# A change to a kernel

A Trainium2 kernel in raw Bass. Each change is traced through the code before it is run; then its result is given, and at the end why.

## The inputs

The reference program's inputs, by name, type and shape:

~~~text
x: float32 [12500, 64]
src: int32 [212500]
dst: int32 [212500]
edge_attr_64: float32 [212500, 64]
edge_type_8: int32 [212500]
L0_gnn_W1: float32 [64, 128]
L0_gnn_b1: float32 [128]
L0_gnn_gamma: float32 [128]
L0_gnn_bn_beta: float32 [128]
L0_gnn_W2: float32 [128, 64]
L0_gnn_b2: float32 [64]
L0_gnn_scale: float32 [1]
L1_gnn_W: float32 [64, 128]
L1_gnn_b: float32 [64]
L2_gnn_W: float32 [64, 64]
L2_gnn_c: float32 [1]
L3_gnn_conv_weights: float32 [8, 4, 64, 16]
L3_gnn_attn_l: float32 [8, 4, 16]
L3_gnn_attn_r: float32 [8, 4, 16]
L3_gnn_h_bias: float32 [64]
~~~

## The kernel

This version passes the check below. Parts that the changes do not touch are left out, as marked.

~~~python
from contextlib import ExitStack
import concourse.bass as bass
from concourse import mybir
F32 = mybir.dt.float32
BF16 = mybir.dt.bfloat16
I32 = mybir.dt.int32
ALU = mybir.AluOpType
ACT = mybir.ActivationFunctionType
AX = mybir.AxisListType.X
N, E, D, H = 12500, 212500, 64, 128
RELS, HEADS, DH = 8, 4, 16
P = 128
NP, NB = 125, 100
TILES = 4
W = P * TILES
SLOTS = 4
CHUNKS = SLOTS * -(-E // (SLOTS * W))
EP = CHUNKS * W
# ... lines 19 to 23 left out
EVEN = 112
# ... lines 25 to 30 left out
BLOCKS = -(-N // P)
BT = 8
RUN_BITS = 4
RUN = 1 << RUN_BITS
PARTS = 8
PC = PER // PARTS
NK = -(-(P * PC + BLOCKS * (RUN - 1)) // (P * RUN))
# ... lines 38 to 48 left out
HALVES = 2
# ... lines 50 to 57 left out
def build(nc, x, src, dst, edge_attr, edge_type, w0a, b0a, gamma, beta, w0b, b0b, scale0,
          w1, b1, w2, c2, w3, al3, ar3, b3, out):
    with ExitStack() as whole:
# ... lines 61 to 75 left out
        table1 = dram("table1", (N, D), F32)
# ... lines 77 to 80 left out
        scan0 = dram("scan0", (EP, 2 * D), F32)
        scan1 = dram("scan1", (EP, D), F32)
        scan3 = dram("scan3", (EP, 2 * D), F32)
        max_b = dram("max_b", (D, HALF), F32)
        def sb(name, shape, dt, ctx=whole):
            return ctx.enter_context(nc.sbuf_tensor(name, shape, dt))
        def counter(names, ctx):
            return [nc.alloc_semaphore(name=n) for n in names.split()]
# ... lines 89 to 97 left out
        X = sb("X", [NP, NB, D], F32)
        Hn = sb("Hn", [NP, NB, D], F32)
        T = sb("T", [NP, NB, D], F32)
        eps5 = sb("eps5", [NP, 1], F32)
# ... lines 102 to 114 left out
        def bcs(a, at, width=D):
            return a[:, :, None].broadcast_to([NP, at.stop - at.start, width])
        def nodes(a):
            return a.rearrange("(p b) f -> p b f", p=NP)
# ... lines 119 to 128 left out
        def load_indices(sp, rows, sem):
            by_step = rows.rearrange("(h c p k) -> p h c k", h=HALVES, p=P, k=TILES)
            for q in range(IDX_PIECES):
                at = slice(q * STEPS // IDX_PIECES, (q + 1) * STEPS // IDX_PIECES)
                for h in range(HALVES):
                    sp.dma_start(idx_all[:, h, at, :], by_step[:, h, at, :]).then_inc(sem, 16)
        def mark_row(c):
            return marks_g[bass.ds(c * W, W), :].rearrange("(a n) t -> a n t", a=1).broadcast_to([REL_HEADS, W, 2])
        def stepper(eng, sem):
            count = [0]
            def step(ins):
                count[0] += 1
                ins.then_inc(sem, 1)
                eng.wait_ge(sem, count[0])
            return step
        def layernorm_std(act, small, eps5, var_ready, std_ready, k=1, at=slice(0, NB)):
            act.wait_ge(var_ready, k)
            nc.scalar.activation(small[:, 1, at], small[:, 1, at], ACT.Sqrt, bias=eps5, scale=1.0 / D).then_inc(std_ready, 1)
        def layernorm_relu(dve, step, small, xin, hout, var_ready, std_ready, k=1, at=slice(0, NB)):
# ... lines 148 to 162 stand in the diff
            above_f = sb("above_f", [P, P], F32, ctx)
            bins_f = sb("bins_f", [P, BLOCKS], F32, ctx)
# ... lines 165 to 197 left out
            with nc.Block() as block:
                @block.sync
                def _(sp):
# ... lines 201 to 207 left out
                    for p0, p1 in ((0, EVEN), (EVEN, NP)):
                        sp.dma_start(X[p0:p1, :, :], nodes(x)[p0:p1]).then_inc(got_x, 16)
# ... lines 210 to 269 left out
                def _(dve):
                    chain = nc.alloc_semaphore(name="prep_step")
# ... lines 272 to 330 left out
        with nc.cleanup_on_exit(), ExitStack() as ctx:
# ... lines 332 to 336 left out
            before = sb("before", [NP, NB], F32, ctx)
            small = sb("small0", [NP, 2, NB], F32, ctx)
            gathered = counter("gathered0 gathered1 gathered2 gathered3", ctx)
            named, ran, prev_in, prev_out, normed, put, upto_ready, var_ready, std_ready = counter(
# ... lines 341 to 350 left out
            with nc.Block() as block:
# ... lines 352 to 360 left out
                def _(sp):
                    load_indices(sp, src_g, got_idx)
                    sp.wait_ge(normed, 1)
                    sp.dma_start(nodes(table0), Hn[:, :, :]).then_inc(put, 16)
# ... lines 365 to 369 left out
                    sp.wait_ge(put, 16)
# ... lines 371 to 373 left out
                def _(pool):
                    pool.memset(eps5[:, :], 1e-5).then_inc(consts, 1)
                    pool.wait_ge(consts, 1)
                    pool.iota(node_i[:, :], pattern=[[1, NB]], base=0, channel_multiplier=NB).then_inc(named, 1)
                    for b in range(NB):
                        pool.indirect_dma_start(out=rows_p[:, b, :], out_offset=None,
                                                in_=dst_i.rearrange("(r n) -> r n", n=P),
                                                in_offset=bass.IndirectOffsetOnAxis(ap=row_i[:, b:b + 1], axis=0)).then_inc(gathered[b * 4 // NB], 16)
                    for q in range(4):
                        pool.wait_ge(gathered[q], 16 * NB // 4)
                @block.vector
                def _(dve):
# ... lines 386 to 395 left out
                    for q in range(4):
                        at = slice(q * NB // 4, (q + 1) * NB // 4)
                        dve.wait_ge(gathered[q], 16 * NB // 4)
# ... lines 399 to 431 left out
        dest = sb("dest", [P, PARTS, NK], I32, sorting)
# ... lines 433 to 447 left out
        def slot_free(eng, sem, c, each=1, ago=2):
            if not (isinstance(c, int) and c < ago):
                eng.wait_ge(sem, c * each + (1 - ago) * each)
# ... lines 451 to 455 left out
        def softmax_edges(layer):
# ... lines 457 to 459 left out
            with nc.cleanup_on_exit(), ExitStack() as ctx:
# ... lines 461 to 468 left out
                if rel:
                    v_e = buf("v_e", [P, SLOTS, TILES, HALVES * REL_HEADS])
                    wide = buf("wide", [P, 2, TILES, HALVES * D])
# ... lines 472 to 496 left out
                got_mask, got_edge, got_rows, put, put_top = ([sem(f"{n}{b}") for b in range(SLOTS)] for n in (
# ... lines 498 to 507 left out
                with nc.Block() as block:
                    @block.sync
                    def _(sp):
# ... lines 511 to 515 left out
                        def load(c, b, r):
# ... lines 517 to 531 left out
                            for h in range(HALVES):
                                sp.dma_start(part_b[h * D:(h + 1) * D, b, :],
                                             row(part, c + h * STEPS).broadcast_to([D, W])).then_inc(got_mask[b], 16)
                        written_out(STEPS, (1, load))
                        for b in range(SLOTS):
                            sp.wait_ge(put[b], 32 * (STEPS // SLOTS))
# ... lines 538 to 563 left out
                    def _(dve):
# ... lines 565 to 587 left out
                        def maxima(c, b, r):
# ... lines 589 to 610 left out
                            v.tensor_tensor(ps_ex[:, :], ps_ex[:, :], top[:, q, 1:W + 1], ALU.subtract).then_inc(diffed, 1)
# ... lines 612 to 646 left out
                    def _(pe):
                        def count(c, b, r):
# ... lines 649 to 699 left out
                    def _(act):
# ... lines 701 to 728 left out
                        def store(c, b, r):
                            act.wait_ge(copied, c + 1)
                            act.sem_inc(issue, 1)
                            for h in range(HALVES):
                                act.dma_start(edge_rows(scan_out, c + h * STEPS), out_e[:, b, h, :, :]).then_inc(put[b], 16)
# ... lines 734 to 739 left out
        def mean_edges():
            with nc.cleanup_on_exit(), ExitStack() as ctx:
# ... lines 742 to 755 left out
                junk = buf("junk", [P, 4, BLOCKS + PC])
# ... lines 757 to 771 left out
                got_mask, got_rows, put = ([sem(f"{n}{b}") for b in range(SLOTS)] for n in
# ... lines 773 to 794 left out
                with nc.Block() as block:
                    @block.sync
                    def _(sp):
                        def load(c, b, r):
                            slot_free(sp, summed, c, ago=SLOTS)
                            sp.sem_inc(issue, 1)
                            for h in range(HALVES):
                                sp.dma_start(same_b[h * D:(h + 1) * D, b, :],
                                             row(same, c + h * STEPS).broadcast_to([D, W])).then_inc(got_mask[b], 16)
                        def store(c, b, r):
                            sp.wait_ge(copied, c + 1)
                            sp.sem_inc(issue, 1)
                            for h in range(HALVES):
                                sp.dma_start(edge_rows(scan1, c + h * STEPS), out_e[:, b, h, :, :]).then_inc(put[b], 16)
                        steps(sp, STEPS, (0, load), (3, store))
                        for b in range(SLOTS):
                            sp.wait_ge(put[b], 32 * (STEPS // SLOTS))
# ... lines 812 to 893 left out
                    def _(dve):
# ... lines 895 to 911 left out
                        def divide(g):
                            count = [0]
                            def step(ins):
                                count[0] += 1
                                ins.then_inc(split, 1)
                                dve.wait_ge(split, g * 5 + count[0])
# ... lines 918 to 950 left out
        def hyperbolic_edges(c_col, inv_sqrt_c):
            with nc.cleanup_on_exit(), ExitStack() as ctx:
# ... lines 953 to 983 left out
                got_near, got_rows, put = ([sem(f"{n}{b}") for b in range(SLOTS)] for n in ("got_near", "got_rows", "put"))
# ... lines 985 to 993 left out
                with nc.Block() as block:
                    @block.sync
                    def _(sp):
                        sp.dma_start(block_s[:, :], block_g.rearrange("(a n) -> a n", a=1)).then_inc(got_map, 16)
                        sp.dma_start(goes_on[:, :], goes_g.rearrange("(a n) -> a n", a=1).broadcast_to([P, NT])).then_inc(got_map, 16)
# ... lines 999 to 1063 left out
                    def _(act):
                        a = nc.scalar
                        act.wait_ge(placed, 1)
                        a.activation(ps_place[:, :].rearrange("p (k n) -> p k n", n=P),
                                     place[:, None, :].broadcast_to([P, W // P, P]), ACT.Copy).then_inc(spread, 1)
                        def square(c, b, r):
                            act.wait_ge(apart, c + 1)
                            a.activation(diff[:, :, :], diff[:, :, :], ACT.Square).then_inc(squared, 1)
                        def root(c, b, r):
                            act.wait_ge(spaced, c + 1)
                            a.activation(ratio[:, b % 2, :], ratio[:, b % 2, :], ACT.Sqrt).then_inc(rooted, 1)
# ... lines 1075 to 1084 left out
                        def store(c, b, r):
                            act.wait_ge(ran, c * BT + BT)
                            act.sem_inc(issue_a, 1)
                            act.dma_start(run_g[bass.ds(c * (P * BT), P * BT), :].rearrange("(k n) f -> n k f", k=BT),
                                          run[:, b, :, :]).then_inc(put[b], 16)
                        steps(act, CHB, (2, square), (2, root), (2, weigh), (0, move), (3, store))
                        for b in range(SLOTS):
                            act.wait_ge(put[b], 16 * len(range(b, CHB, SLOTS)))
                    @block.vector
                    def _(dve):
# ... lines 1095 to 1099 left out
                        def chain(sem, c, length):
                            count = [0]
                            def step(ins):
                                count[0] += 1
                                assert count[0] <= length
                                ins.then_inc(sem, 1)
                                dve.wait_ge(sem, c * length + count[0])
# ... lines 1107 to 1130 left out
                        def differ(c, b, r):
# ... lines 1132 to 1136 left out
                            v.tensor_tensor(by_halves(diff[:, :, :]), halves_of(ps_src, D + 1)[:, :, :, 0:D],
                                            by_halves(rows_d[:, b, :, :])[:, :, :, 0:D], ALU.subtract).then_inc(apart, 1)
# ... lines 1139 to 1148 left out
                        def ratios(c, b, r):
                            step = chain(r_step, c, 4)
                            q = ratio[:, b % 2, :]
                            dve.wait_ge(rooted, c + 1)
# ... lines 1153 to 1157 left out
                        def messages(c, b, r):
                            dve.wait_ge(weighed, c + 1)
                            v.tensor_tensor(rows_d[:, b, :, D + 1:ROW2], rows_d[:, b, :, D + 1:ROW2],
                                            weight[:, b % 2, :, None].broadcast_to([P, BT, ACC2]), ALU.mult).then_inc(messaged, 1)
                        def runs(c, b, r):
                            dve.wait_ge(multiplied, c + 1)
                            slot_free(dve, put[b], r, each=16, ago=1)
# ... lines 1165 to 1170 left out
                        steps(dve, CHB, (2, differ), (3, messages), (0, compare), (2, distances), (2, ratios), (3, runs))
        def scatter_runs(pool, sem):
            for g in range(PARTS):
# ... lines 1174 to 1184 stand in the diff
        QUARTERS = 4
        FIFTHS = 5
# ... lines 1187 to 1192 stand in the diff
            def __init__(self, ctx, name, K, M, banks_of=None):
                self.K, self.M = K, M
                self.banks = -(-GROUP * M // 512)
                self.wide = self.banks > 1
                self.n = NB if self.wide else GROUPS
                self.per = 1 if self.wide else GROUP
                if banks_of:
                    self.ps_t, self.ps_y = banks_of.ps_t[0:K, :, :], banks_of.ps_y
                else:
                    self.ps_t = ctx.enter_context(nc.psum_tensor(f"{name}_ps_t", [K, 2, 512], F32))
                    self.ps_y = ctx.enter_context(nc.psum_tensor(f"{name}_ps_y", [NP, 2, 2 if self.wide else 1, 512], F32))
                self.rows_t = sb(f"{name}_rows_t", [K, 2, GROUP, NP], F32, ctx)
                self.turned, self.moved, self.multiplied, self.taken = counter(
                    f"{name}_turned {name}_moved {name}_multiplied {name}_taken", ctx)
            def pe(self, pe, rows, weights, lo=0, hi=None, ring=NB):
                hi = hi or self.n
# ... lines 1209 to 1246 left out
        def finish_softmax():
            with nc.cleanup_on_exit(), ExitStack() as ctx:
                big = sb("big", [P, NB * P], F32, ctx)
                UT = 7680
                ut = sb("ut", [P, UT], F32, ctx)
                G = big[0:NP, :].rearrange("p (b f) -> p b f", b=NB)
                Y = big[:, 0:N]
                small = sb("small2", [NP, 4, NB], F32, ctx)
# ... lines 1255 to 1257 left out
                b2row = sb("b2row", [NP, D], F32, ctx)
# ... lines 1259 to 1263 left out
                gathered = counter("n0_gathered0 n0_gathered1 n0_gathered2 n0_gathered3 n0_gathered4", ctx)
                y_sums = sb("y_sums", [H, GROUPS], F32, ctx)
                got_w, ran, sq_ready, rooted, u_ready, turned, moved, hidden, biased, mean_ready, var_done, \
                    std_in, std_out, scaled, relued, z_ready, z_taken, var_ready, std_ready, normed, put, a_step = counter(
# ... lines 1268 to 1271 left out
                def spare(parts, n, m):
                    at, space[0] = space[0], space[0] + n * m
                    assert space[0] <= UT
                    return ut[0:parts, at:at + n * m].rearrange("p (n m) -> p n m", n=n)
                upto = spare(P, PARTS, BLOCKS)
                padded_i = sb("padded_i", [P, 2, HOT], I32, ctx)
# ... lines 1278 to 1289 stand in the diff
                hollow = spare(P, 1, BLOCKS)[:, 0, :]
                final_i = sb("final_i", [P, BLOCKS], I32, ctx)
                tile_no = sb("tile_no", [MAP, 2, 16], F32, ctx)
                row_no = sb("row_no", [P, 1], F32, ctx)
                reached = spare(MAP, 16, BLOCKS)
                block_t = sb("block_t", [MAP, 2, 16], F32, ctx)
# ... lines 1296 to 1308 stand in the diff
                        sp.dma_start(w_a[:, :], w0a).then_inc(got_w, 16)
                        sp.dma_start(w_b[:, :], w0b).then_inc(got_w, 16)
                        for j, a in enumerate((b0a, gamma, beta)):
                            sp.dma_start(cols[:, j:j + 1], col(a)).then_inc(got_w, 16)
                        sp.dma_start(b2row[:, :], spread_row(b0b, NP)).then_inc(got_w, 16)
                        sp.dma_start(scale_c[:, :], spread_row(scale0, NP)).then_inc(got_w, 16)
                        sp.wait_ge(laid_out, 1)
                        sp.dma_start(block_g.rearrange("(p i) -> p i", i=16), block_n[:, :]).then_inc(put_map, 16)
                        sp.dma_start(goes_g.rearrange("(p i) -> p i", i=16), goes_t[:, :]).then_inc(put_map, 16)
                        sp.dma_start(final_g.rearrange("(b n) -> n b", n=P), final_i[:, :],
                                     allow_slow_non_contiguous=True).then_inc(put_map, 16)
# ... lines 1320 to 1327 stand in the diff
                                  allow_small_or_imprecise_dtypes=True).then_inc(named, 1)
                        pool.iota(tile_no[:, 1, :], pattern=[[1, 16]], base=-1, channel_multiplier=16,
                                  allow_small_or_imprecise_dtypes=True).then_inc(named, 1)
                        pool.iota(row_no[:, :], pattern=[[1, 1]], base=0, channel_multiplier=1,
                                  allow_small_or_imprecise_dtypes=True).then_inc(named, 1)
                        pool.iota(run_no[:, :], pattern=[[P, NK]], base=0, channel_multiplier=1,
# ... lines 1334 to 1350 stand in the diff
                        dve.wait_ge(prefixed, 1)
                        step(v.tensor_scalar(padded_i[:, :, :], ps_y[:, :, 0:HOT], float(RUN - 1), None, ALU.add))
# ... lines 1353 to 1357 left out
                        step(v.tensor_tensor(begin[:, :, :], upto[:, :, :], padded[:, :, :], ALU.subtract))
                        step(v.tensor_tensor(begin[:, 1:PARTS, :], begin[:, 1:PARTS, :],
                                             upto[:, 0:PARTS - 1, last:BLOCKS].broadcast_to([P, PARTS - 1, BLOCKS]), ALU.subtract))
                        step(v.tensor_tensor(flat_b(base), ps_before[:, :, 0:HOT], flat_b(begin), ALU.add))
                        step(v.reduce_sum(ends[:, :], padded[:, :, :].rearrange("p g b -> p b g"), AX))
                        step(v.tensor_scalar(tiles_i[:, :], ends[:, :], float(P - 1), None, ALU.add))
                        step(v.tensor_scalar(tiles_i[:, :], tiles_i[:, :], 7, None, ALU.logical_shift_right))
                        step(v.tensor_copy(tiles_f[:, :], tiles_i[:, :]))
                        step(v.tensor_tensor_scan(out=ends[:, :], data0=tiles_f[:, :], data1=tiles_f[:, :], initial=0.0,
# ... lines 1367 to 1377 left out
                        step(v.tensor_scalar(floor[:, :, 0:BLOCKS], begin[:, :, :], 1.0 / RUN, None, ALU.mult))
                        step(v.tensor_tensor(floor[:, :, BLOCKS:BLOCKS + 1], begin[:, :, last:BLOCKS], padded[:, :, last:BLOCKS], ALU.add))
                        step(v.tensor_scalar(floor[:, :, BLOCKS:BLOCKS + 1], floor[:, :, BLOCKS:BLOCKS + 1], 1.0 / RUN, None, ALU.mult))
                        per = PARTS // 2
# ... lines 1382 to 1384 left out
                        step(v.tensor_scalar(hollow[:, :], ends[:, :], -1.0, float(NT + 1), ALU.mult, ALU.add))
                        step(v.tensor_tensor(hollow[:, :], hollow[:, :], tiles_f[:, :], ALU.mult))
                        step(v.scalar_tensor_tensor(hollow[:, :], ends[:, :], -1.0, hollow[:, :], ALU.add, ALU.add))
                        step(v.tensor_scalar(final_i[:, :], hollow[:, :], float(P), row_no[:, :], ALU.mult, ALU.add))
                        for j in range(2):
                            step(v.tensor_tensor(reached[:, :, :], tile_no[:, j, :][:, :, None].broadcast_to([MAP, 16, BLOCKS]),
                                                 ends[0:MAP, None, :].broadcast_to([MAP, 16, BLOCKS]), ALU.is_ge))
                            step(v.reduce_sum(block_t[:, j, :], reached[:, :, :], AX))
# ... lines 1393 to 1414 stand in the diff
                            step(v.tensor_tensor(t, msg, msg, ALU.mult))
                            step(v.reduce_sum(m2[:, at], t, AX))
                            dve.sem_inc(sq_ready, 1)
                            dve.wait_ge(rooted, q + 1)
                            step(v.tensor_scalar(m2[:, at], m2[:, at], 1e-12, None, ALU.max))
                            step(v.reciprocal(inv[:, at], m2[:, at]))
                            step(v.tensor_tensor(inv[:, at], inv[:, at], f2[:, at], ALU.mult))
                            step(v.tensor_scalar(inv[:, at], inv[:, at], scale_c[:, :], None, ALU.mult))
# ... lines 1423 to 1448 stand in the diff
                        for t in range(2):
                            nc.tensor.matmul(ps_before[:, t, 0:HOT], above_b[:, :], count_b[:, t, :], start=True, stop=True)
                            mm = nc.tensor.matmul(ps_y[:, t, 0:HOT], ones_p[:, :], count_b[:, t, :], start=True, stop=True)
                        mm.then_inc(prefixed, 1)
# ... lines 1453 to 1460 stand in the diff
                                    mm = nc.tensor.transpose(ps_t[:, g % 2, k * NP:(k + 1) * NP], T[:, g * GROUP + k, :],
                                                             ident[0:NP, 0:NP])
                                mm.then_inc(turned, 1)
                            if g >= 1:
                                h = g - 1
                                pe.wait_ge(moved, h + 1)
                                if h >= 2:
# ... lines 1468 to 1474 stand in the diff
                            for z in range(z0, z1):
                                mm = nc.tensor.matmul(ps_z[:, g % 2, (z - z0) * D:(z - z0 + 1) * D],
                                                      Y[:, z * NP:(z + 1) * NP], w_b[:, :], start=True, stop=True)
                            mm.then_inc(z_ready, 1)
# ... lines 1479 to 1490 stand in the diff
                                h = g - 1
                                act.wait_ge(hidden, h + 1)
# ... lines 1493 to 1495 left out
                        for h in range(2):
                            a.activation(ut[:, 0:N // 2], Y[:, h * N // 2:(h + 1) * N // 2], ACT.Square, bias=cols[:, 3:4],
                                         accum_out=cols[:, 4 + 3 * h:5 + 3 * h]).then_inc(var_done, 1)
                            act.wait_ge(var_done, h + 1)
                        a.activation(cols[:, 7:8], cols[:, 7:8], ACT.Identity, bias=eps_h[:, :], scale=1.0 / N).then_inc(var_done, 1)
                        act.wait_ge(var_done, 3)
# ... lines 1502 to 1512 stand in the diff
            step(v.tensor_scalar(yc, y, -0.9, 0.9, ALU.max, ALU.min))
            dve.sem_inc(sem_in, 1)
# ... lines 1515 to 1521 left out
            step(v.tensor_tensor(l1, l1, l2, ALU.subtract))
            step(v.tensor_scalar(l1, l1, 0.5, None, ALU.mult))
            step(v.tensor_scalar(q, q, 0.03, None, ALU.is_lt))
            step(v.tensor_tensor(out_f, out_f, l1, ALU.subtract))
# ... lines 1526 to 1529 left out
        def logarithms(act, sem_in, sem_out, k, s, at=slice(0, NB)):
# ... lines 1531 to 1533 left out
        def norms(dve, step, src_rows, out_n, sem_in, sem_out, k, at=slice(0, NB)):
# ... lines 1535 to 1544 left out
        def finish_mean():
            with nc.cleanup_on_exit(), ExitStack() as ctx:
# ... lines 1547 to 1553 left out
                table_p = sb("table2_s", [P, NB, ROW2], F32, ctx)
                table = table_p[0:NP, :, :]
# ... lines 1556 to 1558 left out
                gathered = counter("n1_gathered0 n1_gathered1 n1_gathered2 n1_gathered3 n1_gathered4", ctx)
                got_w, ran, agg_ready, w_turned, w_moved, var_ready, std_ready, ask_root, root, ask_tanh, \
                    tanhed, ask_log, logged, p_ready, put, tabled, c_ready, c_root, scattered = counter(
# ... lines 1562 to 1564 left out
                EACH = GROUPS // FIFTHS
                halves = [slice(h * NB // 2, (h + 1) * NB // 2) for h in range(2)]
                with nc.Block() as block:
                    @block.sync
                    def _(sp):
# ... lines 1570 to 1573 left out
                        for h, at in enumerate(halves):
                            sp.wait_ge(tabled, h + 1)
                            sp.dma_start(nodes(table2[0:N, :])[:, at, :], table[:, at, :]).then_inc(put, 16)
# ... lines 1577 to 1583 stand in the diff
                        pool.wait_ge(scattered, 16 * PARTS * NK)
                    @block.tensor
                    def _(pe):
# ... lines 1587 to 1589 left out
                        for q in range(FIFTHS + 1):
                            if q < FIFTHS:
# ... lines 1592 to 1597 left out
                    def _(act):
# ... lines 1599 to 1602 left out
                        a.activation(c_cols[:, 1:2], c_cols[:, 0:1], ACT.Sqrt).then_inc(c_root, 1)
                        def roots(k, tile):
                            act.wait_ge(ask_root, k)
                            a.activation(tile, tile, ACT.Sqrt).then_inc(root, 1)
# ... lines 1607 to 1634 left out
                    def _(dve):
# ... lines 1636 to 1648 left out
                        def aggregate(q):
                            at, here = fifth(q), fifth(q % 2)
                            step(v.tensor_copy(G[:, here, D:2 * D], Hn[:, at, :]))
                            dve.wait_ge(gathered[q], 16 * FIFTH)
# ... lines 1653 to 1686 left out
                        for h, at in enumerate(halves):
                            q, g = table[:, at, 0:D], table[:, at, D + 2:ROW2]
                            f1, f2, t1, n1, k_ = s1[:, at], s2[:, at], tmp[:, at], tn[:, at], k1[:, at]
# ... lines 1690 to 1696 left out
                            dve.wait_ge(tanhed, FIFTHS + h + 1)
# ... lines 1698 to 1713 left out
        def finish_hyperbolic():
            with nc.cleanup_on_exit(), ExitStack() as ctx:
# ... lines 1716 to 1726 left out
                got_w, ran, var_ready, std_ready, ask_root, root, ask_tanh, tanhed, ask_exp, exped, h_ready, got_final = counter(
                    "n2_got_w n2_ran n2_var_ready n2_std_ready n2_ask_root n2_root n2_ask_tanh n2_tanhed "
                    "n2_ask_exp n2_exped n2_h n2_got_final", ctx)
                put = counter("n2_put0 n2_put1 n2_put2 n2_put3", ctx)
                put_v, copied, got_idx = counter("n2_putv n2_copied n2_got_idx", ctx)
                EACH = NB // QUARTERS
                den, fac, tmp, zn, th, nf = (s[:, j, :] for j in range(4, 10))
                with nc.Block() as block:
                    @block.sync
                    def _(sp):
# ... lines 1737 to 1744 left out
                        for g in range(NB):
                            sp.wait_ge(copied, g + 1)
                            sp.dma_start(t3s[:, g, :], rows_o[:, g % DEEP, :, :].rearrange("p r f -> p (r f)")).then_inc(put[g % DEEP], 16)
                        for b in range(DEEP):
                            sp.wait_ge(put[b], 16 * NB // DEEP)
# ... lines 1750 to 1768 left out
                    def _(act):
                        a = nc.scalar
                        def power(q):
                            act.wait_ge(ask_exp, q + 1)
                            a.activation(T[:, quarter(q), :], T[:, quarter(q), :], ACT.Exp).then_inc(exped, 1)
                        def length(q):
                            act.wait_ge(ask_root, q + 1)
                            a.activation(zn[:, quarter(q)], zn[:, quarter(q)], ACT.Sqrt).then_inc(root, 1)
# ... lines 1777 to 1781 left out
                        def take(g):
                            act.wait_ge(lin3.multiplied, g + 1)
                            if g >= DEEP:
                                act.wait_ge(put[g % DEEP], 16 * (g // DEEP))
# ... lines 1786 to 1793 left out
                        for q in range(QUARTERS):
                            for g in range(q * EACH, (q + 1) * EACH):
                                at, rest = divmod(g - q * EACH, EACH // len(chain))
# ... lines 1797 to 1803 left out
                    def _(dve):
# ... lines 1805 to 1812 left out
                        for q in range(QUARTERS):
# ... lines 1814 to 1816 left out
                            f1, f2, t1, n1 = fac[:, at], nf[:, at], tmp[:, at], zn[:, at]
# ... lines 1818 to 1838 left out
        def finish_relational():
            with nc.cleanup_on_exit(), ExitStack() as ctx:
                G_p = sb("G3", [P, NB, 2 * D], F32, ctx)
                G = G_p[0:NP, :, :]
                b_row = sb("b3_row", [NP, D], F32, ctx)
                gathered = counter("n3_gathered0 n3_gathered1 n3_gathered2 n3_gathered3 n3_gathered4", ctx)
                got_w, ran, done, put = counter("n3_got_w n3_ran n3_done n3_put", ctx)
                with nc.Block() as block:
                    @block.sync
                    def _(sp):
                        sp.dma_start(b_row[:, :], spread_row(b3, NP)).then_inc(got_w, 16)
                        for q in range(FIFTHS):
                            sp.wait_ge(done, q + 1)
                            sp.dma_start(nodes(out)[:, fifth(q), :], X[:, fifth(q), :]).then_inc(put, 16)
# ... lines 1853 to 1859 stand in the diff
                    def _(dve):
                        v = nc.vector
                        step = stepper(dve, ran)
                        dve.wait_ge(got_w, 16)
                        step(v.tensor_tensor(X[:, :, :], X[:, :, :], b_row[:, None, :].broadcast_to([NP, NB, D]), ALU.add))
                        for q in range(FIFTHS):
                            at = fifth(q)
                            dve.wait_ge(gathered[q], 16 * FIFTH)
# ... lines 1868 to 1871 left out
                            step(v.tensor_tensor(msg, msg, has_edge[:, at][:, :, None].broadcast_to([NP, FIFTH, D]), ALU.mult))
                            step(v.tensor_tensor(X[:, at, :], X[:, at, :], msg, ALU.add))
# ... lines 1874 to 1901 left out
~~~

## The check

Each version is built for the chip and then run in the instruction-level simulator with its race detector on. The run must end, and the outputs must be finite and agree with the reference within bounds. A version can fail by a data race, a semaphore race, a deadlock, NaN or inf, wrong values, a read of memory that it has not written, or a refusal by the build. The simulator fills memory that was never written with NaN and refuses most reads of bytes that still belong to an earlier tile.

## Change 1, to the kernel above

~~~diff
--- before.py
+++ after.py
@@ -148,15 +148,13 @@
             v = nc.vector
             m, r, xa, ha, ta = small[:, 0, at], small[:, 1, at], xin[:, at, :], hout[:, at, :], T[:, at, :]
             step(v.reduce_sum(m, xa, AX))
-            step(v.tensor_scalar(m, m, 1.0 / D, None, ALU.mult))
-            step(v.tensor_tensor(ha, xa, bcs(m, at), ALU.subtract))
+            step(v.scalar_tensor_tensor(ha, bcs(m, at), -1.0 / D, xa, ALU.mult, ALU.add))
             step(v.tensor_tensor(ta, ha, ha, ALU.mult))
             step(v.reduce_sum(r, ta, AX))
             dve.sem_inc(var_ready, 1)
             dve.wait_ge(std_ready, k)
             step(v.reciprocal(r, r))
-            step(v.tensor_tensor(ha, ha, bcs(r, at), ALU.mult))
-            step(v.tensor_scalar(ha, ha, 0.0, None, ALU.max))
+            step(v.scalar_tensor_tensor(ha, ha, 0.0, bcs(r, at), ALU.max, ALU.mult))
         with nc.cleanup_on_exit(), ExitStack() as ctx:
             zeros = sb("zeros", [P, TILES * ROW2], F32, ctx)
             empty = sb("empty", [P, NT], F32, ctx)
@@ -1174,11 +1172,11 @@
                 for k in range(NK):
                     pool.indirect_dma_start(out=perm, out_offset=bass.IndirectOffsetOnAxis(ap=dest[:, g, k:k + 1], axis=0),
                                             in_=in_runs[:, g, k * RUN:(k + 1) * RUN], in_offset=None).then_inc(sem, 16)
-        def gather_last(pool, into, table, sems):
+        def gather_last(pool, into, table, sems, ends):
             for b in range(NB):
                 pool.indirect_dma_start(out=into[:, b, :], out_offset=None, in_=table,
                                         in_offset=bass.IndirectOffsetOnAxis(ap=last_edge[:, b:b + 1], axis=0)) \
-                    .then_inc(sems[b * len(sems) // NB], 16)
+                    .then_inc(sems[sum(b >= end for end in ends)], 16)
         GROUP = 4
         GROUPS = NB // GROUP
         DEEP = 4
@@ -1187,6 +1185,10 @@
         FIFTH = NB // FIFTHS
         def fifth(q):
             return slice(q * FIFTH, (q + 1) * FIFTH)
+        EQUAL = tuple(range(FIFTH, NB + 1, FIFTH))
+        UNEQUAL = (24, 48, 72, 88, 100)
+        def piece(q):
+            return slice(UNEQUAL[q - 1] if q else 0, UNEQUAL[q])
         def quarter(q):
             return slice(q * (NB // QUARTERS), (q + 1) * (NB // QUARTERS))
         class Linear:
@@ -1278,12 +1280,12 @@
                 padded = spare(P, PARTS, BLOCKS)
                 begin = spare(P, PARTS, BLOCKS)
                 goal = spare(P, PARTS, BLOCKS)
-                floor = spare(P, PARTS, BLOCKS + 1)
+                floor = sb("floor", [P, PARTS, BLOCKS + 1], F32, ctx)
                 shift_r = spare(P, PARTS, BLOCKS + 1)
-                dest_f = spare(P, PARTS, NK)
+                dest_f = sb("dest_f", [P, PARTS, NK], F32, ctx)
                 run_no = sb("run_no", [P, NK], F32, ctx)
                 trash_no = sb("trash_no", [P, PARTS], F32, ctx)
-                junk = spare(P, 2, BLOCKS + 1)
+                junk = sb("junk0", [P, 2, BLOCKS + 1], F32, ctx)
                 tiles_i = sb("tiles_i", [P, BLOCKS], I32, ctx)
                 tiles_f = spare(P, 1, BLOCKS)[:, 0, :]
                 ends = spare(P, 1, BLOCKS)[:, 0, :]
@@ -1296,13 +1298,14 @@
                 block_n = sb("block_n", [MAP, 16], I32, ctx)
                 goes_t = sb("goes_t", [MAP, 16], F32, ctx)
                 ps_before = ctx.enter_context(nc.psum_tensor("n0_ps_before", [P, 2, 512], F32))
-                prefixed, named, laid_out, put_map, sent = counter("n0_prefixed n0_named n0_laid_out n0_put_map n0_sent", ctx)
+                prefixed, named, laid_out, put_map, sent, h_squared = counter(
+                    "n0_prefixed n0_named n0_laid_out n0_put_map n0_sent n0_hsquared", ctx)
                 COLS = GROUP * NP
                 def ring(g):
                     return slice(g % DEEP * COLS, (g % DEEP + 1) * COLS)
                 ZG = 8
-                zgroups = [(z, min(z + ZG, (q + 1) * FIFTH)) for q in range(FIFTHS) for z in range(q * FIFTH, (q + 1) * FIFTH, ZG)]
-                PER_FIFTH = len(zgroups) // FIFTHS
+                zgroups = [(z, min(z + ZG, piece(q).stop), q) for q in range(FIFTHS) for z in range(piece(q).start, piece(q).stop, ZG)]
+                pieces_of_groups = {piece(q).start // GROUP: q for q in range(FIFTHS)}
                 with nc.Block() as block:
                     @block.sync
                     def _(sp):
@@ -1320,8 +1323,9 @@
                         sp.wait_ge(put_map, 48)
                         for q in range(FIFTHS):
                             sp.wait_ge(normed, q + 1)
-                            sp.dma_start(nodes(table1)[:, fifth(q), :], Hn[:, fifth(q), :]).then_inc(put, 16)
-                        sp.wait_ge(put, 16 * FIFTHS)
+                            for some in (slice(0, EVEN), slice(EVEN, NP)):
+                                sp.dma_start(nodes(table1)[some, piece(q), :], Hn[some, piece(q), :]).then_inc(put, 16)
+                        sp.wait_ge(put, 32 * FIFTHS)
                     @block.gpsimd
                     def _(pool):
                         pool.iota(tile_no[:, 0, :], pattern=[[1, 16]], base=0, channel_multiplier=16,
@@ -1334,17 +1338,15 @@
                                   allow_small_or_imprecise_dtypes=True).then_inc(named, 1)
                         pool.iota(trash_no[:, :], pattern=[[NK * P, PARTS]], base=TRASH, channel_multiplier=0,
                                   allow_small_or_imprecise_dtypes=True).then_inc(named, 1)
-                        gather_last(pool, big[:, :].rearrange("p (b f) -> p b f", b=NB), scan0, gathered)
+                        gather_last(pool, big[:, :].rearrange("p (b f) -> p b f", b=NB), scan0, gathered, UNEQUAL)
                         for q in range(FIFTHS):
-                            pool.wait_ge(gathered[q], 16 * FIFTH)
+                            pool.wait_ge(gathered[q], 16 * (piece(q).stop - piece(q).start))
                     @block.vector
                     def _(dve):
                         v = nc.vector
                         step = stepper(dve, ran)
                         m2, f2, inv = small[:, 0, :], small[:, 1, :], small[:, 2, :]
                         step(v.memset(eps_h[:, :], 1e-5))
-                        step(v.tensor_tensor(T[:, :, :], Hn[:, :, :], Hn[:, :, :], ALU.mult))
-                        step(v.reduce_sum(f2, T[:, :, :], AX))
                         def flat_b(a):
                             return a[:, :, :].rearrange("p (t j) b -> p t (j b)", t=2)
                         last = BLOCKS - 1
@@ -1393,22 +1395,24 @@
                         step(v.tensor_tensor(goes_t[:, :], block_t[:, 0, :], block_t[:, 1, :], ALU.is_equal))
                         step(v.tensor_scalar(block_n[:, :], block_t[:, 0, :], float(BLOCKS - 1), None, ALU.min))
                         dve.sem_inc(laid_out, 1)
-                        for g in range(PARTS):
-                            for k in range(NK):
-                                if g * NK + k >= 2:
-                                    dve.wait_ge(sent, g * NK + k - 1)
-                                v.scalar_tensor_tensor(junk[:, (g * NK + k) % 2, :], floor[:, g, :], run_no[:, k:k + 1],
+                        def goals(lo, hi):
+                            for at in range(lo, hi):
+                                g, k = divmod(at, NK)
+                                if at >= 2:
+                                    dve.wait_ge(sent, at - 1)
+                                v.scalar_tensor_tensor(junk[:, at % 2, :], floor[:, g, :], run_no[:, k:k + 1],
                                                        ps_before[:, g // per, (g % per) * (BLOCKS + 1):(g % per + 1) * (BLOCKS + 1)],
                                                        ALU.is_le, ALU.mult, accum_out=dest_f[:, g, k:k + 1]).then_inc(sent, 1)
-                        dve.wait_ge(sent, PARTS * NK)
-                        step(v.tensor_tensor(dest[:, :, :], dest_f[:, :, :], run_no[:, None, :].broadcast_to([P, PARTS, NK]), ALU.add))
                         dve.wait_ge(got_w, 16 * 7)
-                        step(v.tensor_tensor(X[:, :, :], X[:, :, :], b2row[:, None, :].broadcast_to([NP, NB, D]), ALU.add))
                         for q in range(FIFTHS):
-                            at = fifth(q)
-                            dve.wait_ge(gathered[q], 16 * FIFTH)
+                            at = piece(q)
+                            count = at.stop - at.start
                             den, msg, t = G[:, at, 0:D], G[:, at, D:P], T[:, at, :]
-                            wide = [NP, FIFTH, D]
+                            wide = [NP, count, D]
+                            step(v.tensor_tensor(X[:, at, :], X[:, at, :], b2row[:, None, :].broadcast_to(wide), ALU.add))
+                            dve.wait_ge(h_squared, q + 1)
+                            step(v.reduce_sum(f2[:, at], t, AX))
+                            dve.wait_ge(gathered[q], 16 * count)
                             step(v.reciprocal(den, den))
                             step(v.tensor_tensor(msg, msg, den, ALU.mult))
                             step(v.scalar_tensor_tensor(msg, msg, 1e-7, has_edge[:, at][:, :, None].broadcast_to(wide), ALU.add, ALU.mult))
@@ -1423,26 +1427,31 @@
                             step(v.tensor_tensor(t, msg, inv[:, at][:, :, None].broadcast_to(wide), ALU.mult))
                             step(v.tensor_tensor(t, t, Hn[:, at, :], ALU.add))
                             dve.sem_inc(u_ready, 1)
+                            if q < 3:
+                                goals(q * NK, (q + 1) * NK)
+                        goals(3 * NK, 5 * NK)
                         dve.wait_ge(biased, GROUPS)
                         mean, var, mult, shift = (cols[:, j:j + 1] for j in range(3, 7))
                         step(v.reduce_sum(mean, y_sums[:, :], AX))
                         step(v.tensor_scalar(mean, mean, -1.0 / N, None, ALU.mult))
                         dve.sem_inc(mean_ready, 1)
+                        goals(5 * NK, PARTS * NK)
+                        dve.wait_ge(sent, PARTS * NK)
+                        step(v.tensor_tensor(dest[:, :, :], dest_f[:, :, :], run_no[:, None, :].broadcast_to([P, PARTS, NK]), ALU.add))
                         dve.wait_ge(std_out, 1)
                         step(v.reciprocal(mult, var))
                         step(v.tensor_tensor(mult, mult, cols[:, 1:2], ALU.mult))
                         step(v.tensor_tensor(shift, mean, mult, ALU.mult))
                         step(v.tensor_tensor(shift, shift, cols[:, 2:3], ALU.add))
                         dve.sem_inc(scaled, 1)
-                        for g, (z0, z1) in enumerate(zgroups):
+                        for g, (z0, z1, q) in enumerate(zgroups):
                             dve.wait_ge(z_ready, g + 1)
                             v.tensor_tensor(X[:, z0:z1, :], X[:, z0:z1, :],
                                             ps_z[:, g % 2, 0:(z1 - z0) * D].rearrange("p (b f) -> p b f", f=D), ALU.add) \
                                 .then_inc(z_taken, 1)
-                            q, rest = divmod(g + 1, PER_FIFTH)
-                            if rest == 0:
+                            if z1 == piece(q).stop:
                                 dve.wait_ge(z_taken, g + 1)
-                                layernorm_relu(dve, step, small, X, Hn, var_ready, std_ready, q, fifth(q - 1))
+                                layernorm_relu(dve, step, small, X, Hn, var_ready, std_ready, q + 1, piece(q))
                                 dve.sem_inc(normed, 1)
                     @block.tensor
                     def _(pe):
@@ -1453,8 +1462,8 @@
                         pe.wait_ge(got_w, 16 * 7)
                         for g in range(GROUPS + 1):
                             if g < GROUPS:
-                                if g % (GROUPS // FIFTHS) == 0:
-                                    pe.wait_ge(u_ready, g * FIFTHS // GROUPS + 1)
+                                if g in pieces_of_groups:
+                                    pe.wait_ge(u_ready, pieces_of_groups[g] + 1)
                                 if g >= 2:
                                     pe.wait_ge(moved, g - 1)
                                 for k in range(GROUP):
@@ -1468,7 +1477,7 @@
                                     pe.wait_ge(biased, h - 1)
                                 nc.tensor.matmul(ps_y[:, h % 2, 0:COLS], w_a[:, :], ut[0:D, ring(h)],
                                                  start=True, stop=True).then_inc(hidden, 1)
-                        for g, (z0, z1) in enumerate(zgroups):
+                        for g, (z0, z1, q) in enumerate(zgroups):
                             pe.wait_ge(relued, g + 1)
                             if g >= 2:
                                 pe.wait_ge(z_taken, g - 1)
@@ -1479,12 +1488,14 @@
                     @block.scalar
                     def _(act):
                         a = nc.scalar
+                        for q in range(FIFTHS):
+                            a.activation(T[:, piece(q), :], Hn[:, piece(q), :], ACT.Square).then_inc(h_squared, 1)
                         for g in range(GROUPS + 1):
                             if g < GROUPS:
-                                if g % (GROUPS // FIFTHS) == 0:
-                                    q = g * FIFTHS // GROUPS
+                                if g in pieces_of_groups:
+                                    q = pieces_of_groups[g]
                                     act.wait_ge(sq_ready, q + 1)
-                                    a.activation(small[:, 0:2, fifth(q)], small[:, 0:2, fifth(q)], ACT.Sqrt).then_inc(rooted, 1)
+                                    a.activation(small[:, 0:2, piece(q)], small[:, 0:2, piece(q)], ACT.Sqrt).then_inc(rooted, 1)
                                 act.wait_ge(turned, g + 1)
                                 a.activation(ut[0:D, ring(g)], ps_t[:, g % 2, 0:COLS], ACT.Copy).then_inc(moved, 1)
                             if g >= 1:
@@ -1502,11 +1513,11 @@
                         a.activation(cols[:, 4:5], cols[:, 4:5], ACT.Sqrt, bias=cols[:, 7:8], scale=1.0 / N).then_inc(std_out, 1)
                         act.wait_ge(scaled, 1)
                         for q in range(FIFTHS + 2):
-                            for z0, z1 in zgroups[q * PER_FIFTH:(q + 1) * PER_FIFTH]:
+                            for z0, z1, _ in (each for each in zgroups if each[2] == q):
                                 a.activation(Y[:, z0 * NP:z1 * NP], Y[:, z0 * NP:z1 * NP], ACT.Relu, bias=cols[:, 6:7],
                                              scale=cols[:, 5:6]).then_inc(relued, 1)
                             if q >= 2:
-                                layernorm_std(act, small, eps5[:, :], var_ready, std_ready, q - 1, fifth(q - 2))
+                                layernorm_std(act, small, eps5[:, :], var_ready, std_ready, q - 1, piece(q - 2))
         def atanh_over(dve, step, sem_in, sem_out, k, y, norm, s, out_f, at=slice(0, NB)):
             v = nc.vector
             yc, l1, l2, q = (s[:, j, at] for j in range(4))
@@ -1577,7 +1588,7 @@
                         sp.wait_ge(put, 32)
                     @block.gpsimd
                     def _(pool):
-                        gather_last(pool, table_p[:, :, 0:D], scan1, gathered)
+                        gather_last(pool, table_p[:, :, 0:D], scan1, gathered, EQUAL)
                         scatter_runs(pool, scattered)
                         for q in range(FIFTHS):
                             pool.wait_ge(gathered[q], 16 * FIFTH)
@@ -1853,7 +1864,7 @@
                         sp.wait_ge(put, 16 * FIFTHS)
                     @block.gpsimd
                     def _(pool):
-                        gather_last(pool, G_p, scan3, gathered)
+                        gather_last(pool, G_p, scan3, gathered, EQUAL)
                         for q in range(FIFTHS):
                             pool.wait_ge(gathered[q], 16 * FIFTH)
                     @block.vector
~~~

### Trace

1. Hunks in order.
- `layernorm_relu`: a scale and a subtract become one `scalar_tensor_tensor`; a multiply and a max become another. Touches `small`, `xin`, `hout`.
- `gather_last`: new `ends` argument chooses the semaphore.
- New `EQUAL`, `UNEQUAL`, `piece`.
- `floor`, `dest_f`, `junk` leave `ut` for their own SBUF tensors.
- New semaphore `h_squared`; `zgroups` become triples; `pieces_of_groups` is added.
- sync: each table1 piece goes out as two DMAs, `put` total 32 * 5.
- gpsimd: `UNEQUAL` gathers and their final waits.
- vector: the Hn square goes to ScalarE; f2 and the X bias are done per piece; the goal loop is cut up by `goals(lo, hi)`; the `dest` add moves later.
- tensor and scalar: piece boundaries in place of fifths, and five new Square activations.
- The other two `gather_last` callers pass `EQUAL`.

2. Layernorm algebra. After `reduce_sum(m, xa)`, m holds the sum S. The new line gives S * (-1/64) + x, which is x minus the mean. Does anything printed later want m as the mean? The rest of the function reads only `ha`, `ta` and `r`, so no. The last line gives max(ha, 0) * r. r is the reciprocal of a square root taken with bias 1e-5, so it is positive and finite, and this equals max(ha * r, 0). Both outputs are SBUF, both inputs start at partition 0, and the stride-0 broadcast is an input only. Each is wrapped in `step`, so the next read waits.

3. Gather counts. Ends are (24, 48, 72, 88, 100). b=0 gives 0 true comparisons, index 0; b=23 index 0; b=24 index 1; b=71 index 2; b=72 index 3; b=88 index 4; b=99 index 4. The counts are 24, 24, 24, 16, 12, and the waits `16 * count` on vector and `16 * (piece(q).stop - piece(q).start)` on gpsimd are 384, 384, 384, 256, 192. Every wait needs the full total of its own semaphore, so no partial set of DMA increments can meet one. `EQUAL` is (20, 40, 60, 80, 100), which maps b to b // 20, matching the unchanged waits `16 * FIFTH`. `EQUAL` is assigned before either finish function is called.

4. Piece and group alignment. Starts 0, 24, 48, 72, 88 divided by GROUP=4 give keys 0, 6, 12, 18, 22. At g=6 PE waits for `u_ready` 2 and ScalarE for `sq_ready` 2; at g=22 both wait for 5. The first group of each piece is thus the first that touches it, and group 5 ends at block 24 exactly.

5. Can ScalarE at g=6 block VectorE? It waits for `sq_ready` 2, while hidden group 5 is still unbiased. VectorE reaches that increment through `h_squared`, `gathered[1]` and, after piece 0, `goals(0, NK)`, which waits only on its own `sent`. None of these depends on group 5. `biased` is waited for after every `u_ready`, so no cycle forms.

6. Y over G. Both lie in `big`. Y for group h ends at column 500(h+1); G for its blocks ends at 512(h+1). At piece 0, Y reaches 3000 while G of block 24 begins at 3072, so a later gather or reader is not hit. At the last, 12500 is below 12800. The pieces' G reads are finished before `u_ready` is raised, since `step` waits after the final add.

7. New ScalarE squares. `a.activation(T[:, piece(q), :], Hn[:, piece(q), :], ACT.Square)` waits for nothing. Could VectorE write or read T too early? In piece q it does `dve.wait_ge(h_squared, q + 1)`, then reads `t` into f2, and only later writes `msg * msg` there. The removed whole-T multiply had no other printed reader. ScalarE is a strict FIFO by the Trainium skill's TensorE page, and the five increments come from that engine alone. Hn is rewritten only in `layernorm_relu`, after `h_squared` 5. PE transposes T after `u_ready`, which follows the overwriting steps. Left-out lines 1255 to 1271 could place scratch in T.

8. f2. It is `small[:, 1, :]`, filled for `at` before `sq_ready`; ScalarE then roots `small[:, 0:2, piece(q)]`, the same columns. Piece q+1 columns are disjoint. Every column 0 to 99 is reduced before it is read.

9. Delayed goals against `ut`. PE/ScalarE now overwrite `ut[0:D, ring(g)]`, 2000 columns, during `goals`, and ScalarE later writes `ut[:, 0:N // 2]`, 6250 columns, during `goals(5 * NK, ...)`. What does a goal read? It reads `floor`, `run_no`, `ps_before`, and writes `junk`, `dest_f`. The three that had lain in `ut` are now own tensors; `run_no` already was. The shift table is read through `ps_before`, not `shift_r`. `ends`, `tiles_f`, `hollow` and `reached` are consumed before `laid_out`. So nothing late remains in `ut`, and its allocations shrink, keeping the assert.

10. `ps_before` holds two banks of its own. PE writes it only before `prefixed`; VectorE reads 4 * 99 = 396 columns per bank. PE's transposes and hidden matmuls go to `ps_t` and `ps_y`. No bank is shared with the delayed reads. PSUM is one of each instruction's tensor inputs, the other being SBUF, as VectorE permits.

11. Goal coverage. Calls cover 0..NK, NK..2NK, 2NK..3NK, 3NK..5NK, 5NK..8NK. For at=2 the wait is `sent` 1, freeing junk slot 0; the numbering runs on across calls. The last wait is 8NK before `dest` is formed, and `scatter_runs` uses `dest` only in the later block. `per` is assigned before `goals`.

12. zgroups. Pieces give 3, 3, 3, 2, 2 groups, 13 in all: (0,8) first, (72,80) tenth, (96,100) last, at most 512 columns of `ps_z`. All three engines use this list. ScalarE's loop issues relus for q=0, 1, 2, then std with k=1 for piece 0; at q=6, std k=5 for piece 4. VectorE passes `q + 1` and `piece(q)`: 1 to 5. PE waits for `z_taken` g-1 from g=2, unchanged. VectorE's `z1 == piece(q).stop` is true at groups 2, 5, 8, 10, 12.

13. X. The bias is added per piece before any z add, after `got_w` 112, and the pieces cover 100 blocks. Sync issues 2 DMAs of 16 for each of five pieces, giving 160, equal to `32 * FIFTHS`; partitions 0:112 and 112:125 cover all 125.

14. Space and names. The new tensors cost 3168 + 792 bytes plus 32 * NK per partition; `PER` is left out, and the total cannot be formed. The growth is a few KiB. Names `floor`, `dest_f`, `junk0` clash with none printed.

15. Weighing. No fault follows from the printed lines. The riskiest new access is the late `goals` reading its tables while ScalarE fills `ut`; `floor = sb("floor", ...)` and its two companions close it. The leftover risks are the SBUF total and unseen scratch. The forecast is that the version passes.

Verdict before the run: it passes the check (chance of passing: 84 in 100).

### Result

The version passed the check. It also gave the right result on a Trainium2 chip.

## Why change 1 passed

A near version failed with a data race:

~~~text
RaceCondition: Single-core race (core 0)
READ(ut) without proper synchronization with prior op WRITE(ut) which is Activation instruction #1732, but this READ is only synchronized with Activation instructions through #1731.
Prior Instruction I-22564 : ACT Activation wait:S[n0_mean]>=1 out=[dt.float32@ut_set:[[7680, 128], [1, 6250]], dt.float32@cols_set+4:[[8, 128], [1, 1]]] in=[dt.float32@big_set:[[12800, 128], [1, 6250]], dt.float32@cols_set+3:[[8, 128], [1, 1]], 1, 0] func=ActivationFunctionType.Square  update:S[n0_var]++1
[cut]
~~~

From that version to this one:

~~~diff
--- before.py
+++ after.py
@@ -1281,10 +1281,10 @@
                 begin = spare(P, PARTS, BLOCKS)
                 goal = spare(P, PARTS, BLOCKS)
-                floor = spare(P, PARTS, BLOCKS + 1)
+                floor = sb("floor", [P, PARTS, BLOCKS + 1], F32, ctx)
                 shift_r = spare(P, PARTS, BLOCKS + 1)
-                dest_f = spare(P, PARTS, NK)
+                dest_f = sb("dest_f", [P, PARTS, NK], F32, ctx)
                 run_no = sb("run_no", [P, NK], F32, ctx)
                 trash_no = sb("trash_no", [P, PARTS], F32, ctx)
-                junk = spare(P, 2, BLOCKS + 1)
+                junk = sb("junk0", [P, 2, BLOCKS + 1], F32, ctx)
                 tiles_i = sb("tiles_i", [P, BLOCKS], I32, ctx)
                 tiles_f = spare(P, 1, BLOCKS)[:, 0, :]
~~~

The easiest place to break was the goal loop. The earlier kernel ran it, and waited `dve.wait_ge(sent, PARTS * NK)`, before any `u_ready`. Every ScalarE write of `ut` in this block was therefore behind it.

Now `goals(5 * NK, PARTS * NK)` and the `dest` add follow `dve.sem_inc(mean_ready, 1)`. That increment also releases ScalarE's `a.activation(ut[:, 0:N // 2], ...)`, which writes 6250 columns. VectorE waits for ScalarE again only at `std_out`, after the `dest` add, so nothing orders the two.

What keeps it right is `floor = sb("floor", ...)`, with `dest_f` and `junk0` also given their own tensors. `run_no` already had one, and the shift operand is read from `ps_before`. The late goals then touch no byte of `ut`.

The near version left the three as `spare(...)` pieces of `ut`. Its message names a `READ(ut)` unordered with the Square that waits for `n0_mean` and writes `[1, 6250]` of `ut_set`. Counting the printed `spare` calls from 0, `floor` would take columns 3136 to 3927, beyond the 2000-column ring but inside the Square's range. The start of `space` is left out. The reader is not printed; likely it is a late goal reading `floor`, or the `dest` add reading `dest_f`.

The rule, that a read and a write of the same bytes on two engines need a wait, comes from the message; the overview page says the same of unsynchronised engines.

The trace in hindsight. Step 9 decided it: it lists what a late goal reads and finds none of it in `ut`, naming the three moved tensors.

One phrase there is false: "PE/ScalarE now overwrite `ut[0:D, ring(g)]`". Only ScalarE writes it, by the Copy activation; PE reads it as the moving operand. The finding stands.

The counts 24, 24, 24, 16, 12, the 13 z groups, `put` at 160, 396 columns, and 3168 and 792 bytes recount correctly. Step 14 left the SBUF total open because `PER` is left out, and step 7 left open scratch in T on unprinted lines. The pass settles both for this build and the simulator's run.

To carry over. When work is moved past a semaphore increment that releases another engine, list every buffer the moved instructions read or write and check that none shares bytes with scratch which that engine then overwrites.
